# A change to a kernel

A Trainium2 kernel in raw Bass for eight cores. Each change is traced through the code before it is run; then its result is given, and at the end why.

## The inputs

From the reference program:

~~~python
kernel_name = 'mk_seq_postln_d1_jaxref_1024_c9778b'
def setup_inputs(seed: int = 0):
    np.random.seed(seed)
    _w = jnp.asarray
    def _L0_attn_setup():
        import jax, jax.numpy as jnp
        import numpy as np
        HEADS = 16
        DIM_HEAD = 64
        WINDOW = 128
        LOOK_BACKWARD = 1
        LOOK_FORWARD = 0
        THETA = 10000.0
        PAD_VALUE = -1
        def look_around(x, backward, forward, pad_value, axis):
            w = x.shape[axis]
            size = backward + forward + 1
            pads = [(0, 0)] * x.ndim
            pads[axis] = (backward, forward)
            p = jnp.pad(x, pads, constant_values=pad_value)
            segs = [jax.lax.slice_in_dim(p, s, s + w, axis=axis) for s in range(size)]
            return jnp.concatenate(segs, axis=axis + 1)
        def rotate_half(t):
            t1, t2 = jnp.split(t, 2, axis=-1)
            return jnp.concatenate([-t2, t1], axis=-1)
        key = jax.random.key(seed)
        k1, k2, k3 = jax.random.split(key, 3)
        dim = 1024
        x = jax.random.normal(k1, (4, 4096, dim), dtype=jnp.float32)
        W_qkv = jax.random.normal(k2, (dim, 3 * HEADS * DIM_HEAD), dtype=jnp.float32) * dim ** (-0.5)
        W_out = jax.random.normal(k3, (HEADS * DIM_HEAD, dim), dtype=jnp.float32) * (HEADS * DIM_HEAD) ** (-0.5)
        return {'x': x, 'W_qkv': W_qkv, 'W_out': W_out}
    _L0_attn_in = _L0_attn_setup()
    def _L0_ffn_setup():
        import jax, jax.numpy as jnp
        import numpy as np
        DIM = 1024
        HIDDEN = 3072
        SCALE = 1.0 / 127.0
        def _dequant(w_int, dtype):
            return w_int.astype(dtype) * jnp.asarray(SCALE, dtype)
        key = jax.random.key(seed)
        k_x, k_g, k_u, k_d = jax.random.split(key, 4)
        x = jax.random.normal(k_x, (4, 2048, DIM), dtype=jnp.float32)
        w_gate = jax.random.randint(k_g, (HIDDEN, DIM), -127, 128, dtype=jnp.int32)
        w_up = jax.random.randint(k_u, (HIDDEN, DIM), -127, 128, dtype=jnp.int32)
        w_down = jax.random.randint(k_d, (DIM, HIDDEN), -127, 128, dtype=jnp.int32)
        return {'x': x, 'w_gate': w_gate, 'w_up': w_up, 'w_down': w_down}
    _L0_ffn_in = _L0_ffn_setup()
    _d = {
        "L0_attn_x": _L0_attn_in["x"],
        "L0_attn_W_qkv": _L0_attn_in["W_qkv"],
        "L0_attn_W_out": _L0_attn_in["W_out"],
        "L0_ffn_w_gate": _L0_ffn_in["w_gate"],
        "L0_ffn_w_up": _L0_ffn_in["w_up"],
        "L0_ffn_w_down": _L0_ffn_in["w_down"],
    }
    _x0 = _d["L0_attn_x"]
    _d["L0_attn_x"] = jax.random.normal(jax.random.fold_in(jax.random.key(seed), 1), (16, 2048, 1024), dtype=_x0.dtype)
    del _x0
    return _d
~~~

## The kernel

This version passes the check below.

~~~python
import numpy as np
import ml_dtypes
import concourse.bass as bass
import concourse.mybir as mybir
from concourse.bass_utils import run_bass_kernel_spmd
from contextlib import ExitStack
F32 = mybir.dt.float32
F16 = mybir.dt.float16
BF16 = mybir.dt.bfloat16
I32 = mybir.dt.int32
AF = mybir.ActivationFunctionType
ALU = mybir.AluOpType
NCORES = 8
B, S, D = 16, 2048, 1024
H, DH, WS = 16, 64, 128
HID = 3072
SEQ_PER_CORE = B // NCORES
TOK = SEQ_PER_CORE * S
TILE = 512
NT = TOK // TILE
TPS = NT // SEQ_PER_CORE
WPT = TILE // WS
DC = D // 128
HC = HID // 128
NPAIR = 8
NQKV = 24
LEAD = 7
THETA = 10000.0
ESHIFT = 5.0
EPS = 1e-5
QKV_BANK = [0, 1, 2, 3] + [(4, 6, 7, 5)[i % 4] for i in range(20)]
D_BANK = [6, 7, 6, 7, 6, 7, 6, 7]
O_BANK = [[7, 6], [7, 6], [7, 6], [6, 7]]
def _host_tables():
    inv_freq = 1.0 / THETA ** (np.arange(0, DH, 2, dtype=np.float64) / DH)
    d_in_head = np.arange(128) % 64
    freq_p = inv_freq[d_in_head % 32]
    ang = np.arange(S, dtype=np.float64)[None, :] * freq_p[:, None]
    sign = np.where(d_in_head < 32, -1.0, 1.0)[:, None]
    cs = np.stack([np.cos(ang).reshape(128, TPS, TILE), (np.sin(ang) * sign).reshape(128, TPS, TILE)], axis=2)
    j = np.arange(128)[:, None]
    i = np.arange(128)[None, :]
    tabs = {
        "cs": np.ascontiguousarray(cs.transpose(1, 0, 2, 3).reshape(TPS, 128, 2 * TILE)).astype(np.float16),
        "mask": np.concatenate([(j >= i), (j <= i)], axis=1).astype(np.float16) * np.float16(65504.0),
        "id16": np.eye(128).astype(np.float16),
        "idbf": np.eye(128).astype(ml_dtypes.bfloat16),
    }
    consts = np.zeros((128, 8), dtype=np.float32)
    consts[:, 0] = -ESHIFT
    consts[:, 1] = 1.0 / 127.0
    consts[:, 2] = 1.0 / (127.0 * 127.0)
    consts[:, 3] = EPS
    consts[:, 4] = -0.5
    consts[:, 5] = DH ** (-0.5)
    tabs["consts"] = consts
    return tabs
def build_core_program():
    nc = bass.Bass("TRN2", target_bir_lowering=False)
    x_fm = nc.dram_tensor("x_fm", [SEQ_PER_CORE, D, S], F32, kind="ExternalInput").ap()
    x_tm = nc.dram_tensor("x_tm", [SEQ_PER_CORE, S, D], F32, kind="ExternalInput").ap()
    wqk_d = nc.dram_tensor("wqk_d", [16, 128, 1024], F32, kind="ExternalInput").ap()
    wv_d = nc.dram_tensor("wv_d", [8, 128, 1024], F32, kind="ExternalInput").ap()
    wo_d = nc.dram_tensor("wo_d", [8, 128, 1024], F32, kind="ExternalInput").ap()
    wgu_d = nc.dram_tensor("wgu_d", [HC, 128, 2048], I32, kind="ExternalInput").ap()
    wd_d = nc.dram_tensor("wd_d", [HC, 128, 1024], I32, kind="ExternalInput").ap()
    out_tm = nc.dram_tensor("out_tm", [SEQ_PER_CORE, S, D], F32, kind="ExternalOutput").ap()
    wqk_sc = nc.dram_tensor("wqk_sc", [16, 128, 1024], F16, kind="Internal").ap()
    wgu_sc = nc.dram_tensor("wgu_sc", [HC, 128, 2048], BF16, kind="Internal").ap()
    cst = {k: nc.inline_tensor(v, "c_" + k).ap() for k, v in _host_tables().items()}
    with ExitStack() as top:
        sb = lambda name, shape, dt: top.enter_context(nc.sbuf_tensor(name, shape, dt))
        consts = sb("consts", [128, 8], F32)
        mask = sb("mask", [128, 256], F16)
        id16 = sb("id16", [128, 128], F16)
        idbf = sb("idbf", [128, 128], BF16)
        cs = sb("cs", [128, 2 * TILE], F16)
        wv = sb("wv", [128, 8 * 1024], F16)
        wo = sb("wo", [128, 8 * 1024], F16)
        wd = sb("wd", [128, HC * 1024], BF16)
        gu = [sb(f"gu{i}", [128, 2048], BF16) for i in range(3)]
        qk = [sb(f"qk{i}", [128, 1024], F16) for i in range(3)]
        h_sb = sb("h_sb", [128, HC * TILE], BF16)
        x16 = sb("x16", [128, DC * TILE], F16)
        q_sb = sb("q_sb", [128, DC * TILE], F16)
        k_sb = sb("k_sb", [128, DC * 640], F16)
        vhat = sb("vhat", [128, 5 * 1040], F16)
        qraw = [sb(f"qraw{i}", [128, 1024], F16) for i in range(2)]
        rotb = [sb(f"rotb{i}", [128, 1024], F16) for i in range(2)]
        pt = [sb(f"pt{i}", [128, 1024], F16) for i in range(2)]
        attn_tm = sb("attn_tm", [128, 1024], F16)
        attn_fm = sb("attn_fm", [128, 1024], F16)
        xt = [sb(f"xt{i}", [128, 1024], F16) for i in range(2)]
        r1 = sb("r1", [128, 1024], F16)
        y_tm = sb("y_tm", [128, WPT * 1024], BF16)
        y_fm = sb("y_fm", [128, DC * TILE], BF16)
        r2 = [sb(f"r2_{i}", [128, 1024], F32) for i in range(2)]
        recb = sb("recb", [128, 8], F32)
        st1 = sb("st1", [128, 12], F32)
        ag1 = sb("ag1", [128, 2], F32)
        rs1 = sb("rs1", [128, 2], F32)
        st2 = sb("st2", [128, 12], F32)
        ag2 = sb("ag2", [128, 2], F32)
        rs2 = sb("rs2", [128, 2], F32)
        ps = lambda name, shape: top.enter_context(nc.psum_tensor(name, shape, F32))
        sc = ps("sc", [128, 2048])
        pvb = ps("pvb", [128, 1024])
        dn = ps("dn", [128, 1024])
        def bank(b):
            if b < 4:
                return sc[:, b * 512:(b + 1) * 512]
            if b < 6:
                return pvb[:, (b - 4) * 512:(b - 3) * 512]
            return dn[:, (b - 6) * 512:(b - 5) * 512]
        names = ["const", "tab", "ones", "x16", "wv", "wo", "wd0", "wd1", "qkc",
                 "qk_mm", "v_mm", "s_mm", "pv_mm", "t_mm", "o_mm", "ty_mm", "g_mm", "u_mm", "d_mm",
                 "qk_ev", "v_ev", "exp", "t_ev", "ty_ev", "silu", "ln1", "rstd1", "ln2", "rstd2",
                 "rope_c", "rope_s", "rope", "mask", "rec", "nrm", "r1", "bn1", "ag1", "y", "h",
                 "r2", "bn2", "ag2", "fin", "carry"]
        names += [f"{n}{i}" for n in ("gu_ld", "qk_ld", "qk1_ld") for i in range(3)]
        names += [f"{n}{i}" for n in ("rot", "xt_ld", "out_st") for i in range(2)]
        names += [f"q0_ld{i}" for i in range(16)]
        names += [f"gu_cv{i}" for i in range(12)]
        G = {n: top.enter_context(nc.semaphore("s_" + n)) for n in names}
        gu_ld = [G[f"gu_ld{i}"] for i in range(3)]
        qk_ld = [G[f"qk_ld{i}"] for i in range(3)]
        qk1_ld = [G[f"qk1_ld{i}"] for i in range(3)]
        rot = [G[f"rot{i}"] for i in range(2)]
        xt_ld = [G[f"xt_ld{i}"] for i in range(2)]
        out_st = [G[f"out_st{i}"] for i in range(2)]
        q0_ld = [G[f"q0_ld{i}"] for i in range(16)]
        a_sb = [pt[i].ap().bitcast(BF16)[:, 0:TILE] for i in range(2)]
        gu_cv = [G[f"gu_cv{i}"] for i in range(12)]
        h16 = h_sb.ap().bitcast(F16)
        q0_home = [h16[:, i * 1024:(i + 1) * 1024] for i in range(12)]
        q0_home += [gu[i // 2].ap().bitcast(F16)[:, (i % 2) * 1024:(i % 2 + 1) * 1024] for i in range(4)]
        k3 = k_sb.ap().rearrange("p (c n) -> p c n", c=DC)
        q3 = q_sb.ap().rearrange("p (c n) -> p c n", c=DC)
        y3 = y_fm.ap().rearrange("p (c n) -> p c n", c=DC)
        v4 = vhat.ap().rearrange("p (s h c) -> p s h c", s=5, h=H)
        pv3 = pvb.ap().rearrange("p (h c) -> p h c", h=8)
        tr16 = pvb.ap().bitcast(F16)[:, 0:1024]
        trbf = pvb.ap().bitcast(BF16)[:, 1024:2048]
        cosb = cs[:, 0:TILE].unsqueeze(1).broadcast_to([128, 2, TILE])
        sinb = cs[:, TILE:2 * TILE].unsqueeze(1).broadcast_to([128, 2, TILE])
        maskb = mask.ap().unsqueeze(1).broadcast_to([128, 4, 256])
        def rows_of(t, w):
            c0 = (t % TPS) * TILE + w * 128
            return t // TPS, c0, c0 + 128
        def on_tensor(e):
            def qkv(t, i):
                dst = bank(QKV_BANK[i])
                if i == 0:
                    e.wait_ge(G["x16"], 16 * 2 * (t + 1))
                if i == 5 and t:
                    e.wait_ge(G["r1"], 8 * (t - 1) + 7)
                if i == 6 and t:
                    e.wait_ge(G["r1"], 8 * (t - 1) + 8)
                if i >= 8:
                    if i - 4 < 16:
                        e.wait_ge(G["qk_ev"], 16 * t + i - 3)
                    else:
                        e.wait_ge(G["v_ev"], 8 * t + i - 19)
                if i < 16:
                    if t == 0:
                        wt = q0_home[i]
                        e.wait_ge(q0_ld[i], 16)
                    else:
                        n = 16 * (t - 1) + i
                        wt = qk[n % 3]
                        if t == 1:
                            e.wait_ge(qk1_ld[n % 3], 16 * (n // 3 + 1))
                        else:
                            e.wait_ge(qk_ld[n % 3], 16 * len(range(n % 3, n + 1, 3)) - 16 * len(range(n % 3, 16, 3)))
                    for dc in range(DC):
                        mm = e.matmul(out=dst, lhsT=wt[:, dc * 128:(dc + 1) * 128],
                                      rhs=x16[:, dc * TILE:(dc + 1) * TILE],
                                      start=(dc == 0), stop=(dc == DC - 1))
                    mm.then_inc(G["qk_mm"], 1)
                else:
                    w, half = (i - 16) // 2, i % 2
                    if t == 0 and i == 16:
                        e.wait_ge(G["wv"], 16 * 8)
                    for dc in range(DC):
                        mm = e.matmul(out=dst, lhsT=x16[:, dc * TILE + w * 128:dc * TILE + (w + 1) * 128],
                                      rhs=wv[:, dc * 1024 + half * 512:dc * 1024 + (half + 1) * 512],
                                      start=(dc == 0), stop=(dc == DC - 1))
                    mm.then_inc(G["v_mm"], 1)
            def scores(t, u):
                w, g = u // 4, u % 4
                sb0 = (u % 2) * 1024
                if u < 2 and t:
                    e.wait_ge(G["h"], 24 * t - 1 + u)
                for pp in range(2):
                    c = 2 * g + pp
                    for blk in range(2):
                        if blk == 0 and w == 0 and t % TPS == 0:
                            continue
                        for sub in range(2):
                            o0 = sb0 + sub * 512 + pp * 256 + blk * 128
                            k0 = c * 640 + (w + blk) * 128
                            q0 = c * TILE + w * 128
                            mm = e.matmul(out=sc[:, o0:o0 + 128],
                                          lhsT=k_sb[sub * 64:sub * 64 + 64, k0:k0 + 128],
                                          rhs=q_sb[sub * 64:sub * 64 + 64, q0:q0 + 128],
                                          start=True, stop=True)
                mm.then_inc(G["s_mm"], 1)
            def pv(t, p):
                e.wait_ge(G["mask"], 16 * t + 2 * p + 2)
                for u in (2 * p, 2 * p + 1):
                    w, g = u // 4, u % 4
                    for hh in range(4):
                        hd = 4 * g + hh
                        pc = (hh % 2) * 512 + (hh // 2) * 256
                        o0 = (u % 2) * 512 + hh * 128
                        for blk in range(2):
                            only = w == 0 and t % TPS == 0
                            if blk == 0 and only:
                                continue
                            mm = e.matmul(out=pvb[:, o0:o0 + 65],
                                          lhsT=pt[u % 2][:, pc + blk * 128:pc + (blk + 1) * 128],
                                          rhs=v4[:, w + blk, hd, :],
                                          start=(blk == 0 or only), stop=(blk == 1))
                mm.then_inc(G["pv_mm"], 1)
            def down(t, p, c0, c1):
                w, half = p // 2, p % 2
                if p == 0 and c0 == 0:
                    e.wait_ge(G["h"], 24 * (t + 1) - 4)
                    if t == 0:
                        e.wait_ge(G["wd0"], 16 * 12)
                        e.wait_ge(G["wd1"], 16 * 12)
                if p == 0 and c0 <= HC - 4 < c1:
                    late = True
                else:
                    late = False
                for hc in range(c0, c1):
                    if late and hc == HC - 4:
                        e.wait_ge(G["h"], 24 * (t + 1))
                    mm = e.matmul(out=bank(D_BANK[p]),
                                  lhsT=h_sb[:, hc * TILE + w * 128:hc * TILE + (w + 1) * 128],
                                  rhs=wd[:, hc * 1024 + half * 512:hc * 1024 + (half + 1) * 512],
                                  start=(hc == 0), stop=(hc == HC - 1))
                if c1 == HC:
                    mm.then_inc(G["d_mm"], 1)
            def d_bank_free(t, p):
                if t == NT:
                    if p >= 2:
                        e.wait_ge(G["r2"], 8 * (t - 1) + p - 1)
                    return
                if p == 2:
                    e.wait_ge(G["r2"], 8 * (t - 1) + 1)
                elif p >= 3:
                    e.wait_ge(G["r1"], 8 * t + {3: 1, 4: 2, 5: 3, 6: 4, 7: 5}[p])
            def transp(t, w):
                e.wait_ge(G["nrm"], 8 * t + 2 * w + 2)
                for dc in range(DC):
                    mm = e.transpose(out=tr16[:, dc * 128:(dc + 1) * 128],
                                     in_=attn_tm[:, dc * 128:(dc + 1) * 128], identity=id16[:])
                mm.then_inc(G["t_mm"], 1)
            def outp(t, w):
                e.wait_ge(G["t_ev"], 4 * t + w + 1)
                if t == 0 and w == 0:
                    e.wait_ge(G["wo"], 16 * 8)
                for half in range(2):
                    if t:
                        if w < 3:
                            e.wait_ge(G["r2"], 8 * (t - 1) + 2 * w + 2 + half)
                        elif half == 0:
                            e.wait_ge(G["r1"], 8 * t + 6)
                        else:
                            e.wait_ge(G["r2"], 8 * (t - 1) + 8)
                    elif w:
                        e.wait_ge(G["r1"], 8 * t + 2 * w - 1 + half if w < 3 else 8 * t + 6 - half)
                    for f in range(DC):
                        mm = e.matmul(out=bank(O_BANK[w][half]), lhsT=attn_fm[:, f * 128:(f + 1) * 128],
                                      rhs=wo[:, f * 1024 + half * 512:f * 1024 + (half + 1) * 512],
                                      start=(f == 0), stop=(f == DC - 1))
                    mm.then_inc(G["o_mm"], 1)
            def y_transp(t, w):
                e.wait_ge(G["y"], 4 * t + w + 1)
                for dc in range(DC):
                    mm = e.transpose(out=trbf[:, dc * 128:(dc + 1) * 128],
                                     in_=y_tm[:, w * 1024 + dc * 128:w * 1024 + (dc + 1) * 128],
                                     identity=idbf[:])
                mm.then_inc(G["ty_mm"], 1)
            def gate_up(t, hc):
                n = 24 * t + hc
                b0 = 2 * (hc % 2)
                if hc == 0:
                    e.wait_ge(G["ty_ev"], 4 * (t + 1))
                elif hc >= 2:
                    e.wait_ge(G["h"], n - 1)
                e.wait_ge(gu_ld[n % 3], 16 * (n // 3 + 1))
                for part in range(2):
                    for dc in range(DC):
                        mm = e.matmul(out=bank(b0 + part),
                                      lhsT=gu[n % 3][:, part * 1024 + dc * 128:part * 1024 + (dc + 1) * 128],
                                      rhs=y_fm[:, dc * TILE:(dc + 1) * TILE],
                                      start=(dc == 0), stop=(dc == DC - 1))
                    mm.then_inc(G["g_mm"] if part == 0 else G["u_mm"], 1)
            e.wait_ge(G["const"], 16 * 4)
            for i in range(NQKV):
                qkv(0, i)
            for t in range(NT + 1):
                prev = t - 1
                if t == NT:
                    for p in range(NPAIR):
                        d_bank_free(t, p)
                        down(prev, p, 0, HC)
                    break
                e.wait_ge(G["v_ev"], 8 * (t + 1))
                e.wait_ge(G["rope"], 8 * (t + 1))
                for p in range(NPAIR):
                    if p:
                        if p >= 3 and p % 2 == 1:
                            e.wait_ge(G["t_ev"], 4 * t + (p - 3) // 2 + 1)
                        elif p >= 4:
                            e.wait_ge(G["ty_ev"], 4 * t + (p - 4) // 2 + 1)
                        pv(t, p - 1)
                    scores(t, 2 * p)
                    if p == 0:
                        if t:
                            down(prev, 0, 0, HC // 2)
                        scores(t, 1)
                        if t:
                            down(prev, 0, HC // 2, HC)
                        continue
                    scores(t, 2 * p + 1)
                    if p % 2 == 0:
                        w = (p - 2) // 2
                        if t:
                            d_bank_free(t, p)
                            down(prev, p, 0, HC // 2)
                        transp(t, w)
                        if t:
                            down(prev, p, HC // 2, HC)
                        outp(t, w)
                    else:
                        if t:
                            d_bank_free(t, p)
                            down(prev, p, 0, HC)
                        if p >= 3:
                            y_transp(t, (p - 3) // 2)
                e.wait_ge(G["ty_ev"], 4 * t + 3)
                pv(t, 7)
                nxt = t + 1 < NT
                if nxt:
                    qkv(t + 1, 0)
                    qkv(t + 1, 1)
                transp(t, 3)
                if nxt:
                    qkv(t + 1, 2)
                outp(t, 3)
                if nxt:
                    qkv(t + 1, 3)
                    qkv(t + 1, 4)
                    qkv(t + 1, 5)
                y_transp(t, 3)
                if nxt:
                    qkv(t + 1, 6)
                for hc in range(HC):
                    gate_up(t, hc)
                    if nxt and LEAD + hc < NQKV:
                        qkv(t + 1, LEAD + hc)
        def on_scalar(e):
            def qkv_out(t, i):
                src = bank(QKV_BANK[i])
                if i < 16:
                    j = i // 2
                    e.wait_ge(G["qk_mm"], 16 * t + i + 1)
                    if i % 2 == 0 and 8 * t + j >= 2:
                        e.wait_ge(G["rope"], 8 * t + j - 1)
                    e.copy(out=qraw[j % 2][:, (i % 2) * 512:(i % 2 + 1) * 512], in_=src).then_inc(G["qk_ev"], 1)
                else:
                    w, half = (i - 16) // 2, i % 2
                    if t == 0 and i == 16:
                        e.wait_ge(G["ones"], 1)
                    e.wait_ge(G["v_mm"], 8 * t + i - 15)
                    e.copy(out=v4[:, 1 + w, 8 * half:8 * half + 8, 0:64],
                           in_=src.rearrange("p (h c) -> p h c", h=8)).then_inc(G["v_ev"], 1)
            def exp(t, u):
                sb0 = (u % 2) * 1024
                e.wait_ge(G["s_mm"], 16 * t + u + 1)
                if u < 4 and t % TPS == 0:
                    e.activation(out=pt[u % 2].ap().rearrange("p (x c) -> p x c", c=256)[:, :, 128:256],
                                 in_=sc[:, sb0:sb0 + 1024].rearrange("p (x c) -> p x c", c=256)[:, :, 128:256],
                                 func=AF.Exp, bias=consts[:, 0:1],
                                 scale=consts[:, 5:6]).then_inc(G["exp"], 1)
                else:
                    e.activation(out=pt[u % 2][:], in_=sc[:, sb0:sb0 + 1024], func=AF.Exp,
                                 bias=consts[:, 0:1], scale=consts[:, 5:6]).then_inc(G["exp"], 1)
            def t_out(t, w):
                e.wait_ge(G["t_mm"], 4 * t + w + 1)
                e.copy(out=attn_fm[:], in_=tr16).then_inc(G["t_ev"], 1)
            def ty_out(t, w):
                e.wait_ge(G["ty_mm"], 4 * t + w + 1)
                e.copy(out=y3[:, :, w * 128:(w + 1) * 128],
                       in_=trbf.rearrange("p (c n) -> p c n", c=DC)).then_inc(G["ty_ev"], 1)
            def rstd_1(t, w):
                n = 4 * t + w
                e.wait_ge(G["ag1"], n + 1)
                e.activation(out=rs1[:, 0:1], in_=ag1[:, 1:2], func=AF.Ln,
                             bias=consts[:, 3:4]).then_inc(G["ln1"], 1)
                e.wait_ge(G["ln1"], n + 1)
                e.activation(out=rs1[:, 1:2], in_=rs1[:, 0:1], func=AF.Exp,
                             scale=consts[:, 4:5]).then_inc(G["rstd1"], 1)
            def rstd_2(t, w):
                n = 4 * t + w
                e.wait_ge(G["ag2"], n + 1)
                e.activation(out=rs2[:, 0:1], in_=ag2[:, 1:2], func=AF.Ln,
                             bias=consts[:, 3:4]).then_inc(G["ln2"], 1)
                e.wait_ge(G["ln2"], n + 1)
                e.activation(out=rs2[:, 1:2], in_=rs2[:, 0:1], func=AF.Exp,
                             scale=consts[:, 4:5]).then_inc(G["rstd2"], 1)
            def silu(t, hc):
                n = 24 * t + hc
                e.wait_ge(G["g_mm"], n + 1)
                if n >= 2:
                    e.wait_ge(G["h"], n - 1)
                e.activation(out=a_sb[hc % 2], in_=bank(2 * (hc % 2)), func=AF.Silu,
                             scale=consts[:, 1:2]).then_inc(G["silu"], 1)
            e.wait_ge(G["const"], 16 * 4)
            for i in range(NQKV):
                qkv_out(0, i)
            for t in range(NT):
                nxt = t + 1 < NT
                for p in range(NPAIR):
                    exp(t, 2 * p)
                    exp(t, 2 * p + 1)
                    if p % 2 == 0 and p >= 2:
                        if t:
                            rstd_2(t - 1, (p - 2) // 2)
                        t_out(t, (p - 2) // 2)
                    elif p >= 3:
                        rstd_1(t, (p - 3) // 2)
                        ty_out(t, (p - 3) // 2)
                if nxt:
                    qkv_out(t + 1, 0)
                if t:
                    rstd_2(t - 1, 3)
                if nxt:
                    qkv_out(t + 1, 1)
                t_out(t, 3)
                if nxt:
                    qkv_out(t + 1, 2)
                    qkv_out(t + 1, 3)
                rstd_1(t, 3)
                if nxt:
                    qkv_out(t + 1, 4)
                    qkv_out(t + 1, 5)
                ty_out(t, 3)
                if nxt:
                    qkv_out(t + 1, 6)
                for hc in range(HC):
                    silu(t, hc)
                    if nxt and LEAD + hc < NQKV:
                        qkv_out(t + 1, LEAD + hc)
            for w in range(WPT):
                rstd_2(NT - 1, w)
        def on_vector(e):
            def rope_dst(j):
                if j < 4:
                    return k3[:, 2 * j:2 * j + 2, 128:640]
                return q3[:, 2 * j - 8:2 * j - 6, :]
            def rope_cos(t, j):
                if j == 0:
                    e.wait_ge(G["tab"], 16 * (t + 1))
                e.wait_ge(G["qk_ev"], 16 * t + 2 * j + 2)
                e.tensor_tensor(out=rope_dst(j), in0=qraw[j % 2].ap().rearrange("p (c n) -> p c n", c=2),
                                in1=cosb, op=ALU.mult).then_inc(G["rope_c"], 1)
            def rope_sin(t, j):
                n = 8 * t + j
                rb = rotb[j % 2].ap().rearrange("p (c n) -> p c n", c=2)
                e.wait_ge(rot[j % 2], 64 * (n // 2 + 1))
                e.tensor_tensor(out=rb, in0=rb, in1=sinb, op=ALU.mult).then_inc(G["rope_s"], 1)
                e.wait_ge(G["rope_s"], n + 1)
                e.tensor_tensor(out=rope_dst(j), in0=rope_dst(j), in1=rb, op=ALU.add).then_inc(G["rope"], 1)
            def mask_p(t, u):
                e.wait_ge(G["exp"], 16 * t + u + 1)
                p3 = pt[u % 2].ap().rearrange("p (x c) -> p x c", c=256)
                if u < 4 and t % TPS == 0:
                    e.tensor_tensor(out=p3[:, :, 128:256], in0=p3[:, :, 128:256], in1=maskb[:, :, 128:256],
                                    op=ALU.min).then_inc(G["mask"], 1)
                else:
                    e.tensor_tensor(out=p3, in0=p3, in1=maskb, op=ALU.min).then_inc(G["mask"], 1)
            def norm_p(t, p):
                n = 8 * t + p
                e.wait_ge(G["pv_mm"], n + 1)
                e.reciprocal(out=recb.ap().unsqueeze(2), in_=pv3[:, :, 64:65]).then_inc(G["rec"], 1)
                e.wait_ge(G["rec"], n + 1)
                half = p % 2
                e.tensor_tensor(out=attn_tm[:, half * 512:(half + 1) * 512].rearrange("p (h c) -> p h c", h=8),
                                in0=pv3[:, :, 0:64], in1=recb.ap().unsqueeze(2).broadcast_to([128, 8, 64]),
                                op=ALU.mult).then_inc(G["nrm"], 1)
            def res_1(t, w, half):
                n = 4 * t + w
                if half == 0:
                    e.wait_ge(xt_ld[n % 2], 16 * (n // 2 + 1))
                hs = slice(half * 512, (half + 1) * 512)
                e.wait_ge(G["o_mm"], 2 * n + half + 1)
                e.tensor_tensor(out=r1[:, hs], in0=bank(O_BANK[w][half]), in1=xt[n % 2][:, hs],
                                op=ALU.add).then_inc(G["r1"], 1)
                e.wait_ge(G["r1"], 2 * n + half + 1)
                e.bn_stats(out=st1[:, 6 * half:6 * half + 6], in_=r1[:, hs]).then_inc(G["bn1"], 1)
                if half == 1:
                    e.wait_ge(G["bn1"], 2 * n + 2)
                    e.bn_aggr(out=ag1[:], in_=st1[:]).then_inc(G["ag1"], 1)
            def y_norm(t, w):
                n = 4 * t + w
                e.wait_ge(G["rstd1"], n + 1)
                e.tensor_scalar(out=y_tm[:, w * 1024:(w + 1) * 1024], in0=r1[:], scalar1=ag1[:, 0:1],
                                scalar2=rs1[:, 1:2], op0=ALU.subtract, op1=ALU.mult).then_inc(G["y"], 1)
            def res_2(t, p):
                w, half = p // 2, p % 2
                n = 4 * t + w
                hs = slice(half * 512, (half + 1) * 512)
                if half == 0 and n >= 2:
                    e.wait_ge(out_st[n % 2], 16 * (n // 2))
                e.wait_ge(G["d_mm"], 8 * t + p + 1)
                e.scalar_tensor_tensor(out=r2[n % 2][:, hs], in0=bank(D_BANK[p]), scalar=consts[:, 2:3],
                                       in1=y_tm[:, w * 1024 + half * 512:w * 1024 + (half + 1) * 512],
                                       op0=ALU.mult, op1=ALU.add).then_inc(G["r2"], 1)
                e.wait_ge(G["r2"], 8 * t + p + 1)
                e.bn_stats(out=st2[:, 6 * half:6 * half + 6], in_=r2[n % 2][:, hs]).then_inc(G["bn2"], 1)
                if half == 1:
                    e.wait_ge(G["bn2"], 2 * n + 2)
                    e.bn_aggr(out=ag2[:], in_=st2[:]).then_inc(G["ag2"], 1)
            def final(t, w):
                n = 4 * t + w
                e.wait_ge(G["rstd2"], n + 1)
                e.tensor_scalar(out=r2[n % 2][:], in0=r2[n % 2][:], scalar1=ag2[:, 0:1],
                                scalar2=rs2[:, 1:2], op0=ALU.subtract, op1=ALU.mult).then_inc(G["fin"], 1)
            def h_mul(t, hc):
                n = 24 * t + hc
                e.wait_ge(G["silu"], n + 1)
                e.wait_ge(G["u_mm"], n + 1)
                e.tensor_tensor(out=h_sb[:, hc * TILE:(hc + 1) * TILE], in0=a_sb[hc % 2],
                                in1=bank(2 * (hc % 2) + 1), op=ALU.mult).then_inc(G["h"], 1)
            for j in range(8):
                rope_cos(0, j)
                rope_sin(0, j)
            for t in range(NT):
                nxt = t + 1 < NT
                for p in range(NPAIR):
                    if p >= 3 and p % 2 == 1:
                        res_1(t, (p - 3) // 2, 1)
                    if p:
                        norm_p(t, p - 1)
                    mask_p(t, 2 * p)
                    mask_p(t, 2 * p + 1)
                    if p == 4 and (t + 1) % TPS:
                        e.tensor_copy(out=k3[:, :, 0:128], in_=k3[:, :, 512:640]).then_inc(G["carry"], 1)
                        e.tensor_copy(out=vhat[:, 0:1040], in_=vhat[:, 4160:5200]).then_inc(G["carry"], 1)
                    if p % 2 == 0 and p >= 2 and t:
                        final(t - 1, (p - 2) // 2)
                    if p >= 3 and p % 2 == 1:
                        y_norm(t, (p - 3) // 2)
                    if t:
                        res_2(t - 1, p)
                    if p % 2 == 0 and p >= 2:
                        res_1(t, (p - 2) // 2, 0)
                norm_p(t, 7)
                if nxt:
                    rope_cos(t + 1, 0)
                if t:
                    final(t - 1, 3)
                res_1(t, 3, 0)
                if nxt:
                    rope_sin(t + 1, 0)
                res_1(t, 3, 1)
                y_norm(t, 3)
                if nxt:
                    rope_cos(t + 1, 1)
                    rope_sin(t + 1, 1)
                for hc in range(HC):
                    h_mul(t, hc)
                    if not nxt:
                        continue
                    if hc == 0:
                        rope_cos(t + 1, 2)
                        rope_sin(t + 1, 2)
                    elif hc % 2 == 1 and hc <= 9:
                        rope_cos(t + 1, (hc + 5) // 2)
                    elif hc % 2 == 0 and hc <= 10:
                        rope_sin(t + 1, (hc + 4) // 2)
            for p in range(NPAIR):
                res_2(NT - 1, p)
                if p % 2 == 1:
                    final(NT - 1, p // 2)
        def on_gpsimd(e):
            def x16_load(t):
                s, c0 = t // TPS, (t % TPS) * TILE
                for k in range(2):
                    e.dma_start(out=x16.ap().rearrange("p (c n) -> p c n", c=DC)[:, 4 * k:4 * k + 4, :],
                                in_=x_fm[s, 512 * k:512 * (k + 1), c0:c0 + TILE].rearrange(
                                    "(c p) n -> p c n", p=128)).then_inc(G["x16"], 16)
            def xt_load(n):
                s, a, b = rows_of(n // 4, n % 4)
                if n >= 2:
                    e.wait_ge(G["r1"], 2 * (n - 1))
                e.dma_start(out=xt[n % 2][:], in_=x_tm[s, a:b, :]).then_inc(xt_ld[n % 2], 16)
            def gu_conv(hc):
                e.dma_start(out=wgu_sc[hc], in_=wgu_d[hc]).then_inc(gu_cv[hc // 2], 16)
            def qk_first(i):
                if i >= 3:
                    e.wait_ge(G["qk_mm"], 16 + i - 2)
                e.dma_start(out=qk[i % 3][:], in_=wqk_d[i]).then_inc(qk1_ld[i % 3], 16)
            e.memset(vhat[:], 1.0).then_inc(G["ones"], 1)
            x16_load(0)
            for i in range(16):
                e.dma_start(out=q0_home[i], in_=wqk_d[i]).then_inc(q0_ld[i], 16)
            for dc in range(DC):
                e.dma_start(out=wv[:, dc * 1024:(dc + 1) * 1024], in_=wv_d[dc]).then_inc(G["wv"], 16)
            xt_load(0)
            xt_load(1)
            for dc in range(DC):
                e.dma_start(out=wo[:, dc * 1024:(dc + 1) * 1024], in_=wo_d[dc]).then_inc(G["wo"], 16)
            for i in range(3):
                qk_first(i)
            for hc in range(6):
                gu_conv(hc)
            e.wait_ge(G["v_mm"], 8)
            x16_load(1)
            for hc in range(6, 9):
                gu_conv(hc)
            xt_load(2)
            for hc in range(9, 12):
                gu_conv(hc)
            xt_load(3)
            for i in range(3, 16):
                if i - 3 < 12:
                    gu_conv(12 + i - 3)
                qk_first(i)
            for hc in range(HC):
                e.dma_start(out=wd[:, hc * 1024:(hc + 1) * 1024],
                            in_=wd_d[hc]).then_inc(G["wd0"] if hc < 12 else G["wd1"], 16)
            for i in range(16):
                e.dma_start(out=wqk_sc[i], in_=wqk_d[i]).then_inc(G["qkc"], 16)
            for t in range(1, NT):
                if t + 1 < NT:
                    e.wait_ge(G["v_mm"], 8 * (t + 1))
                    x16_load(t + 1)
                for w in range(WPT):
                    xt_load(4 * t + w)
        def on_sync(e):
            def rotate(t, j):
                e.wait_ge(G["qk_ev"], 16 * t + 2 * j + 2)
                for r0 in (0, 64):
                    e.dma_start(out=rotb[j % 2][r0:r0 + 32, :],
                                in_=qraw[j % 2][r0 + 32:r0 + 64, :]).then_inc(rot[j % 2], 16)
                    e.dma_start(out=rotb[j % 2][r0 + 32:r0 + 64, :],
                                in_=qraw[j % 2][r0:r0 + 32, :]).then_inc(rot[j % 2], 16)
            def tab_load(t):
                if t:
                    e.wait_ge(G["rope"], 8 * t)
                e.dma_start(out=cs[:], in_=cst["cs"][t % TPS]).then_inc(G["tab"], 16)
            def gu_load(n):
                if n >= HC * NT:
                    return
                if n >= 3:
                    e.wait_ge(G["u_mm"], n - 2)
                else:
                    e.wait_ge(G["qk_mm"], 16)
                if n < HC and n % 2 == 0:
                    e.wait_ge(gu_cv[n // 2], 16 * 2)
                e.dma_start(out=gu[n % 3][:], in_=wgu_sc[n % HC]).then_inc(gu_ld[n % 3], 16)
            def qk_load(n):
                if n < 16 or n >= 16 * (NT - 1):
                    return
                if n == 16:
                    e.wait_ge(G["qkc"], 16 * 16)
                e.wait_ge(G["qk_mm"], 16 + n - 2)
                e.dma_start(out=qk[n % 3][:], in_=wqk_sc[n % 16]).then_inc(qk_ld[n % 3], 16)
            def store(t, w):
                n = 4 * t + w
                s, a, b = rows_of(t, w)
                e.wait_ge(G["fin"], n + 1)
                e.dma_start(out=out_tm[s, a:b, :], in_=r2[n % 2][:]).then_inc(out_st[n % 2], 16)
            e.dma_start(out=consts[:], in_=cst["consts"]).then_inc(G["const"], 16)
            e.dma_start(out=mask[:], in_=cst["mask"]).then_inc(G["const"], 16)
            e.dma_start(out=id16[:], in_=cst["id16"]).then_inc(G["const"], 16)
            e.dma_start(out=idbf[:], in_=cst["idbf"]).then_inc(G["const"], 16)
            tab_load(0)
            for j in range(8):
                rotate(0, j)
            for t in range(NT):
                nxt = t + 1 < NT
                if nxt:
                    tab_load(t + 1)
                if t == 0:
                    for n in range(3):
                        gu_load(n)
                if t:
                    for w in range(WPT):
                        store(t - 1, w)
                if nxt:
                    for i in range(LEAD):
                        if i % 2 == 1:
                            rotate(t + 1, i // 2)
                        qk_load(16 * t + i + 3)
                for hc in range(HC):
                    gu_load(24 * t + hc + 3)
                    i = LEAD + hc
                    if nxt and i < 16:
                        if i % 2 == 1:
                            rotate(t + 1, i // 2)
                        qk_load(16 * t + i + 3)
            for w in range(WPT):
                store(NT - 1, w)
            e.wait_ge(out_st[0], 16 * 2 * NT)
            e.wait_ge(out_st[1], 16 * 2 * NT)
        with nc.Block("layer") as blk:
            blk.tensor(on_tensor)
            blk.scalar(on_scalar)
            blk.vector(on_vector)
            blk.gpsimd(on_gpsimd)
            blk.sync(on_sync)
        nc.all_engine_barrier()
    return nc
_NC_CACHE = {}
def _get_program():
    if "nc" not in _NC_CACHE:
        _NC_CACHE["nc"] = build_core_program()
    return _NC_CACHE["nc"]
def stage_weights(L0_attn_W_qkv, L0_attn_W_out, L0_ffn_w_gate, L0_ffn_w_up,
                  L0_ffn_w_down):
    w_qkv = np.asarray(L0_attn_W_qkv, dtype=np.float32)
    w_out = np.asarray(L0_attn_W_out, dtype=np.float32)
    wg = np.asarray(L0_ffn_w_gate, dtype=np.int32)
    wu = np.asarray(L0_ffn_w_up, dtype=np.int32)
    wd = np.asarray(L0_ffn_w_down, dtype=np.int32)
    by_col = lambda a, n: a.reshape(8, 128, n, 128).transpose(2, 1, 0, 3).reshape(n, 128, 1024)
    wqk = np.concatenate([by_col(w_qkv[:, 1024:2048], 8), by_col(w_qkv[:, 0:1024], 8)], axis=0)
    wgu = np.concatenate([by_col(wg.T, HC), by_col(wu.T, HC)], axis=2)
    return {"wqk_d": np.ascontiguousarray(wqk),
            "wv_d": np.ascontiguousarray(w_qkv[:, 2048:3072].reshape(8, 128, 1024)),
            "wo_d": np.ascontiguousarray(w_out.reshape(8, 128, 1024)),
            "wgu_d": np.ascontiguousarray(wgu),
            "wd_d": np.ascontiguousarray(wd.T.reshape(HC, 128, 1024))}
def kernel(L0_attn_x, L0_attn_W_qkv, L0_attn_W_out, L0_ffn_w_gate, L0_ffn_w_up,
           L0_ffn_w_down):
    x = np.ascontiguousarray(np.asarray(L0_attn_x, dtype=np.float32))
    wmap = stage_weights(L0_attn_W_qkv, L0_attn_W_out, L0_ffn_w_gate,
                         L0_ffn_w_up, L0_ffn_w_down)
    nc = _get_program()
    in_maps = []
    for c in range(NCORES):
        xc = x[c * SEQ_PER_CORE:(c + 1) * SEQ_PER_CORE]
        m = {"x_fm": np.ascontiguousarray(xc.transpose(0, 2, 1)), "x_tm": np.ascontiguousarray(xc)}
        m.update(wmap)
        in_maps.append(m)
    res = run_bass_kernel_spmd(nc, in_maps, core_ids=list(range(NCORES)))
    out = np.empty((B, S, D), dtype=np.float32)
    for c in range(NCORES):
        out[c * SEQ_PER_CORE:(c + 1) * SEQ_PER_CORE] = res.results[c]["out_tm"]
    return out
if __name__ == "__main__":
    nc = build_core_program()
    print("built ok, n_inst =", nc.n_instructions())
~~~

## The check

Each version is built for the chip and then run in the instruction-level simulator with its race detector on. The run must end, and the outputs must be finite and agree with the reference within bounds. A version can fail by a data race, a semaphore race, a deadlock, NaN or inf, wrong values, a read of memory that it has not written, or a refusal by the build. The simulator fills memory that was never written with NaN and refuses most reads of bytes that still belong to an earlier tile. The race detector takes semaphore waits and drains, with what follows from them, as order. Queue order serves between TensorE's matmuls and transposes, except in the row-tile case below; on another engine it does not order a compute instruction's write after an earlier compute instruction's read, whatever the distance. It also counts as data races, when nothing orders them, two engines on one PSUM bank and 32-partition quadrant, reads included; two matmuls from different row tiles of one tiling mode into one bank and quadrant; and two Pool instructions in which different Q7 cores both read or both write the same 16 partitions, the cores being counted from each operand's start partition. A wait on an engine's compute instruction covers its earlier compute instructions. Most reads of SBUF or PSUM bytes last written under another tensor's name are refused, padding included.

## Change 1, to the kernel above

~~~diff
--- before.py
+++ after.py
@@ -112,15 +112,15 @@
             if b < 6:
                 return pvb[:, (b - 4) * 512:(b - 3) * 512]
             return dn[:, (b - 6) * 512:(b - 5) * 512]
-        names = ["const", "tab", "ones", "x16", "wv", "wo", "wd0", "wd1", "qkc",
+        names = ["const", "tab", "ones", "x16", "wv", "wo", "wd", "qkc",
                  "qk_mm", "v_mm", "s_mm", "pv_mm", "t_mm", "o_mm", "ty_mm", "g_mm", "u_mm", "d_mm",
                  "qk_ev", "v_ev", "exp", "t_ev", "ty_ev", "silu", "ln1", "rstd1", "ln2", "rstd2",
                  "rope_c", "rope_s", "rope", "mask", "rec", "nrm", "r1", "bn1", "ag1", "y", "h",
                  "r2", "bn2", "ag2", "fin", "carry"]
-        names += [f"{n}{i}" for n in ("gu_ld", "qk_ld", "qk1_ld") for i in range(3)]
+        names += [f"{n}{i}" for n in ("gu_ld", "gu0_ld", "qk_ld", "qk1_ld") for i in range(3)]
         names += [f"{n}{i}" for n in ("rot", "xt_ld", "out_st") for i in range(2)]
         names += [f"q0_ld{i}" for i in range(16)]
-        names += [f"gu_cv{i}" for i in range(12)]
+        names += [f"gu_cv{i}" for i in range(12)] + [f"g0_ld{i}" for i in range(12)]
         G = {n: top.enter_context(nc.semaphore("s_" + n)) for n in names}
         gu_ld = [G[f"gu_ld{i}"] for i in range(3)]
         qk_ld = [G[f"qk_ld{i}"] for i in range(3)]
@@ -130,10 +130,13 @@
         out_st = [G[f"out_st{i}"] for i in range(2)]
         q0_ld = [G[f"q0_ld{i}"] for i in range(16)]
         a_sb = [pt[i].ap().bitcast(BF16)[:, 0:TILE] for i in range(2)]
+        gu0_ld = [G[f"gu0_ld{i}"] for i in range(3)]
+        g0_ld = [G[f"g0_ld{i}"] for i in range(12)]
         gu_cv = [G[f"gu_cv{i}"] for i in range(12)]
         h16 = h_sb.ap().bitcast(F16)
         q0_home = [h16[:, i * 1024:(i + 1) * 1024] for i in range(12)]
         q0_home += [gu[i // 2].ap().bitcast(F16)[:, (i % 2) * 1024:(i % 2 + 1) * 1024] for i in range(4)]
+        g0_home = [wd[:, i * 2048:(i + 1) * 2048] for i in range(12)]
         k3 = k_sb.ap().rearrange("p (c n) -> p c n", c=DC)
         q3 = q_sb.ap().rearrange("p (c n) -> p c n", c=DC)
         y3 = y_fm.ap().rearrange("p (c n) -> p c n", c=DC)
@@ -168,10 +171,10 @@
                     else:
                         n = 16 * (t - 1) + i
                         wt = qk[n % 3]
-                        if t == 1:
+                        if t <= 2:
                             e.wait_ge(qk1_ld[n % 3], 16 * (n // 3 + 1))
                         else:
-                            e.wait_ge(qk_ld[n % 3], 16 * len(range(n % 3, n + 1, 3)) - 16 * len(range(n % 3, 16, 3)))
+                            e.wait_ge(qk_ld[n % 3], 16 * len(range(n % 3, n + 1, 3)) - 16 * len(range(n % 3, 32, 3)))
                     for dc in range(DC):
                         mm = e.matmul(out=dst, lhsT=wt[:, dc * 128:(dc + 1) * 128],
                                       rhs=x16[:, dc * TILE:(dc + 1) * TILE],
@@ -227,8 +230,7 @@
                 if p == 0 and c0 == 0:
                     e.wait_ge(G["h"], 24 * (t + 1) - 4)
                     if t == 0:
-                        e.wait_ge(G["wd0"], 16 * 12)
-                        e.wait_ge(G["wd1"], 16 * 12)
+                        e.wait_ge(G["wd"], 16 * HC)
                 if p == 0 and c0 <= HC - 4 < c1:
                     late = True
                 else:
@@ -290,11 +292,19 @@
                     e.wait_ge(G["ty_ev"], 4 * (t + 1))
                 elif hc >= 2:
                     e.wait_ge(G["h"], n - 1)
-                e.wait_ge(gu_ld[n % 3], 16 * (n // 3 + 1))
+                if n < 12:
+                    wt = g0_home[n]
+                    e.wait_ge(g0_ld[n], 16)
+                elif n < HC:
+                    wt = gu[n % 3]
+                    e.wait_ge(gu0_ld[n % 3], 16 * (n // 3 - 3))
+                else:
+                    wt = gu[n % 3]
+                    e.wait_ge(gu_ld[n % 3], 16 * (n // 3 - 7))
                 for part in range(2):
                     for dc in range(DC):
                         mm = e.matmul(out=bank(b0 + part),
-                                      lhsT=gu[n % 3][:, part * 1024 + dc * 128:part * 1024 + (dc + 1) * 128],
+                                      lhsT=wt[:, part * 1024 + dc * 128:part * 1024 + (dc + 1) * 128],
                                       rhs=y_fm[:, dc * TILE:(dc + 1) * TILE],
                                       start=(dc == 0), stop=(dc == DC - 1))
                     mm.then_inc(G["g_mm"] if part == 0 else G["u_mm"], 1)
@@ -601,10 +611,18 @@
                 e.dma_start(out=xt[n % 2][:], in_=x_tm[s, a:b, :]).then_inc(xt_ld[n % 2], 16)
             def gu_conv(hc):
                 e.dma_start(out=wgu_sc[hc], in_=wgu_d[hc]).then_inc(gu_cv[hc // 2], 16)
-            def qk_first(i):
-                if i >= 3:
-                    e.wait_ge(G["qk_mm"], 16 + i - 2)
-                e.dma_start(out=qk[i % 3][:], in_=wqk_d[i]).then_inc(qk1_ld[i % 3], 16)
+            def qk_first(t, i):
+                n = 16 * (t - 1) + i
+                if n >= 3:
+                    e.wait_ge(G["qk_mm"], 16 + n - 2)
+                e.dma_start(out=qk[n % 3][:], in_=wqk_d[i]).then_inc(qk1_ld[n % 3], 16)
+            def gu_first(n):
+                if n >= 15:
+                    e.wait_ge(G["u_mm"], n - 2)
+                e.dma_start(out=gu[n % 3][:], in_=wgu_d[n]).then_inc(gu0_ld[n % 3], 16)
+            def wd_load(i):
+                e.wait_ge(G["u_mm"], i // 2 + 1)
+                e.dma_start(out=wd[:, i * 1024:(i + 1) * 1024], in_=wd_d[i]).then_inc(G["wd"], 16)
             e.memset(vhat[:], 1.0).then_inc(G["ones"], 1)
             x16_load(0)
             for i in range(16):
@@ -616,32 +634,56 @@
             for dc in range(DC):
                 e.dma_start(out=wo[:, dc * 1024:(dc + 1) * 1024], in_=wo_d[dc]).then_inc(G["wo"], 16)
             for i in range(3):
-                qk_first(i)
-            for hc in range(6):
-                gu_conv(hc)
+                qk_first(1, i)
+            for hc in range(4):
+                e.dma_start(out=g0_home[hc], in_=wgu_d[hc]).then_inc(g0_ld[hc], 16)
             e.wait_ge(G["v_mm"], 8)
             x16_load(1)
-            for hc in range(6, 9):
-                gu_conv(hc)
+            for hc in range(4, 8):
+                e.dma_start(out=g0_home[hc], in_=wgu_d[hc]).then_inc(g0_ld[hc], 16)
             xt_load(2)
-            for hc in range(9, 12):
-                gu_conv(hc)
+            for hc in range(8, 12):
+                e.dma_start(out=g0_home[hc], in_=wgu_d[hc]).then_inc(g0_ld[hc], 16)
             xt_load(3)
-            for i in range(3, 16):
-                if i - 3 < 12:
-                    gu_conv(12 + i - 3)
-                qk_first(i)
-            for hc in range(HC):
-                e.dma_start(out=wd[:, hc * 1024:(hc + 1) * 1024],
-                            in_=wd_d[hc]).then_inc(G["wd0"] if hc < 12 else G["wd1"], 16)
-            for i in range(16):
-                e.dma_start(out=wqk_sc[i], in_=wqk_d[i]).then_inc(G["qkc"], 16)
+            for n in range(12, 15):
+                gu_first(n)
+            for i in range(3, 8):
+                qk_first(1, i)
+            for hc in range(12):
+                wd_load(2 * hc)
+                if 8 + hc < 16:
+                    qk_first(1, 8 + hc)
+                wd_load(2 * hc + 1)
+            for n in range(15, HC):
+                gu_first(n)
             for t in range(1, NT):
+                xt_load(4 * t)
+                xt_load(4 * t + 1)
+                if t == 1:
+                    for p in range(NPAIR):
+                        e.wait_ge(G["s_mm"], 16 + 2 * p + 1)
+                        for hc in range(3 * p, 3 * p + 3):
+                            gu_conv(hc)
+                        if p in (5, 7):
+                            xt_load(4 + (p - 1) // 2)
+                    e.wait_ge(G["v_mm"], 16)
+                    x16_load(2)
+                    for i in range(16):
+                        qk_first(2, i)
+                    continue
                 if t + 1 < NT:
                     e.wait_ge(G["v_mm"], 8 * (t + 1))
                     x16_load(t + 1)
-                for w in range(WPT):
-                    xt_load(4 * t + w)
+                if t == 2:
+                    for i in range(16):
+                        e.wait_ge(G["s_mm"], 32 + i + 1)
+                        e.dma_start(out=wqk_sc[i], in_=wqk_d[i]).then_inc(G["qkc"], 16)
+                        if i == 10:
+                            xt_load(10)
+                    xt_load(11)
+                    continue
+                xt_load(4 * t + 2)
+                xt_load(4 * t + 3)
         def on_sync(e):
             def rotate(t, j):
                 e.wait_ge(G["qk_ev"], 16 * t + 2 * j + 2)
@@ -655,19 +697,16 @@
                     e.wait_ge(G["rope"], 8 * t)
                 e.dma_start(out=cs[:], in_=cst["cs"][t % TPS]).then_inc(G["tab"], 16)
             def gu_load(n):
-                if n >= HC * NT:
+                if n < HC or n >= HC * NT:
                     return
-                if n >= 3:
-                    e.wait_ge(G["u_mm"], n - 2)
-                else:
-                    e.wait_ge(G["qk_mm"], 16)
-                if n < HC and n % 2 == 0:
-                    e.wait_ge(gu_cv[n // 2], 16 * 2)
+                e.wait_ge(G["u_mm"], n - 2)
+                if n < 2 * HC and n % 2 == 0:
+                    e.wait_ge(gu_cv[(n - HC) // 2], 16 * 2)
                 e.dma_start(out=gu[n % 3][:], in_=wgu_sc[n % HC]).then_inc(gu_ld[n % 3], 16)
             def qk_load(n):
-                if n < 16 or n >= 16 * (NT - 1):
+                if n < 32 or n >= 16 * (NT - 1):
                     return
-                if n == 16:
+                if n == 32:
                     e.wait_ge(G["qkc"], 16 * 16)
                 e.wait_ge(G["qk_mm"], 16 + n - 2)
                 e.dma_start(out=qk[n % 3][:], in_=wqk_sc[n % 16]).then_inc(qk_ld[n % 3], 16)
@@ -687,9 +726,6 @@
                 nxt = t + 1 < NT
                 if nxt:
                     tab_load(t + 1)
-                if t == 0:
-                    for n in range(3):
-                        gu_load(n)
                 if t:
                     for w in range(WPT):
                         store(t - 1, w)
~~~

### Trace

1. The diff, in order:
   - Semaphores: `wd0`/`wd1` become `wd`; `gu0_ld0..2` and `g0_ld0..11` are new.
   - `g0_home[i]` is a view of `wd`, 2048 columns per slot, 12 slots.
   - `qkv`: `qk1_ld` now serves t = 1 and 2; the `qk_ld` threshold subtracts range 32.
   - `down`: waits `wd` at 16*24.
   - `gate_up`: weights come from `g0_home` for n < 12, from `gu` with `gu0_ld` for n = 12..23, then from `gu` with `gu_ld`.
   - Pool: `qk_first(t, i)`, `gu_first`, `wd_load`; conversions to `wgu_sc` move to t = 1 behind `s_mm`, and those to `wqk_sc` move to t = 2 behind `s_mm`.
   - Sync: `gu_load` starts at n = 24, `qk_load` at n = 32, and the first three `gu_load` calls are gone.

2. Semaphores and space. About 15 semaphores are added and one removed. The list totals a little over one hundred, under the 256 that the Trainium skill's overview gives. No SBUF tensor is added. `g0_home[11]` ends at column 24576 = HC*1024, inside `wd`. The loads cast int32 to bf16 from Pool, and the Trainium skill's DMA page gives casting to that engine. Closed.

3. Does `g0_home` get overwritten by `wd_load` before its readers finish? `wd_load(i)` writes columns i*1024 onward, slot i//2, after `e.wait_ge(G["u_mm"], i // 2 + 1)`. For i = 0 and 1 that is `u_mm` 1, for i = 14 it is 8, for i = 23 it is 12. `u_mm` value k+1 comes with the last matmul of `gate_up(0, k)`, which reads slot k. That matmul followed a wait on `g0_ld[k]`, so the first write of the slot is ordered too. `down` waits for all 24 loads (384). Closed.

4. `gu_first(12)` and `(13)` write `gu[0]` and `gu[1]`, which held q0 homes 12..15, and carry no wait of their own. Pool has passed `e.wait_ge(G["v_mm"], 8)`, which follows qkv(0, 23). Tensor matmuls complete in program order, so the readers (qkv(0, 12..15)) are done, and those had waited on the `q0_ld` semaphores. `gu_first(15)` waits `u_mm` 13, hence `gate_up(0, 12)`; n = 23 waits 21, hence `gate_up(0, 20)`. Thresholds: n = 12 gives 16, n = 15 gives 32, n = 23 gives 16*4. For n = 24, `gu_ld[0]` needs 16*(8-7) = 16. No two loads on one semaphore are in flight together, because the second follows the consumer of the first. Closed.

5. `qk_first` slots. For t = 2, i = 0: n = 16, slot 1, wait `qk_mm` 30, so qkv(1, 13) (n = 13, slot 1) has finished. The consumer waits `qk1_ld[1]` at 16*6, and loads n = 1, 4, 7, 10, 13, 16 are six. For n = 31 the wait is 16*11, and slot 1 has eleven loads. At t = 3, n = 32, slot 2: range(2, 33, 3) has 11 entries and range(2, 32, 3) has 10, leaving 16. Correct.

6. Does the Pool order block t = 0? `wd_load(0)` waits `u_mm` 1, from `gate_up(0, 0)`, which on Tensor follows qkv(1, 6). `qk_first(1, 0..7)` are issued before it. At trip hc = 7, `wd_load(14)` waits `u_mm` 8, then `qk_first(1, 15)` waits `qk_mm` 29. Tensor reaches `gate_up(0, 7)` after qkv(1, 13), whose load was issued at trip hc = 5. qkv(1, 15) comes after `gate_up(0, 8)`. No cycle.

7. Does the later `wgu_sc` conversion block Sync? At t = 0, hc = 21, `gu_load(24)` waits `gu_cv[0]` 32. Pool issues those conversions after `s_mm` 17, from `scores(1, 0)`. That needs `rope` 16, hence `rotate(1, 7)`, which Sync issued at hc = 8. It also needs `h` 23, from t = 0 weights loaded by Pool. `gu_load(26)` waits `gu_cv[1]`, whose hc = 3 conversion follows `s_mm` 19, from `scores(1, 2)`. This comes before any wait on `out_st`. Closed: Sync passes.

8. Does the later `wqk_sc` conversion block Sync in the same way? `qk_load(16 * t + i + 3)` is called with t = 1, i = LEAD + hc. Argument 32 is reached at i = 13, hc = 6. The guard `if n < 32 or n >= 16 * (NT - 1)` lets it through (112 is the upper bound). Then `if n == 32: e.wait_ge(G["qkc"], 16 * 16)` needs all sixteen copies.

9. The only increments of `qkc` are in the Pool branch `t == 2`, each behind `e.wait_ge(G["s_mm"], 32 + i + 1)`: 33 for the first copy, 48 for the last. `s_mm` 33 is the mark of `scores(2, 0)`. On Tensor that stands after all 24 `gate_up(1, hc)` and after `e.wait_ge(G["rope"], 24)`.

10. What has Sync issued when it stops at t = 1, hc = 6? The `gu_load` calls up to 24 + 6 + 3 = 33, and `rotate(2, 0..6)`; `rotate(2, 6)` goes with i = 13, just before the blocked call. Still behind it are `gu_load(34)` from hc = 7 and `rotate(2, 7)` from i = 15. No other queue issues either. `gate_up(1, 10)` (n = 34, slot 1) waits `gu_ld[1]` at 16*(11-7) = 64. Loads in slot 1 so far are n = 25, 28, 31: 48. Tensor stops there.

11. The cycle: Sync waits on `qkc`, Pool on `s_mm` 33, Tensor on `gu_ld[1]` 64, and that load sits behind Sync's wait. A second arm runs through `rope` 24: `rope_sin(2, 7)` needs `rot[1]` from the unissued `rotate(2, 7)`. In the earlier code the same wait at t = 0 was met by copies that Pool issued with no `s_mm` wait, after the t = 1 loads, so no such loop existed.

12. Can Pool get to the t = 2 branch and find `s_mm` already at 33? `s_mm` holds 32 after t = 1, from sixteen score units in each of two tiles. Only `scores(2, 0)` adds the next one. The loop depends on no timing.

13. Remaining: `xt_load(10)` waits `r1` 18 and `xt_load(11)` waits `r1` 20; both would be reached in time, but lie past the stall.

14. Weighing: buffer reuse, counts and casts in steps 2 to 6 are ordered, and no race shows before the stall. The wait at n = 32 is unsatisfiable on every schedule. The forecast is a hang in the second tile's feed-forward phase.

Verdict before the run: it deadlocks (chance of passing: 2 in 100).

### Result

The version deadlocked.

~~~text
DeadlockException: Deadlock detected!
simulate(): machine quiescent with 5 timeline(s) still parked — deadlock:
  Core 0: PE waits for SP, SP waits for PL, PL waits for PE.
  Core 0: PE is stuck at I-2284 (EventSemaphore, just before kernel.py:306): s_gu_ld1 (Sem145) is 48 and must be >= 64. SP I-14697 (DMACopy, kernel.py:705) would add 16, but comes 5 instructions after I-14692, where SP is stuck; 52 more instructions would add to it.
  Core 0: SP is stuck at I-14692 (EventSemaphore, just before kernel.py:712): s_qkc (Sem107) is 0 and must be >= 256. PL I-14446 (DMACopy, kernel.py:680) would add 16, but comes 4 instructions after I-14442, where PL is stuck; 15 more instructions would add to it.
  Core 0: PL is stuck at I-14442 (EventSemaphore, just before kernel.py:604): s_v_mm (Sem109) is 17 and must be >= 24. PE I-2309 (Matmult, kernel.py:188) would add 1, but comes 25 instructions after I-2284, where PE is stuck; 46 more instructions would add to it.
  Core 0: ACT is stuck at I-10619 (EventSemaphore, just before kernel.py:430): s_g_mm (Sem115) is 34 and must be >= 35. PE I-2292 (Matmult, kernel.py:306) would add 1, but comes 8 instructions after I-2284, where PE is stuck; 157 more instructions would add to it.
  Core 0: DVE is stuck at I-12416 (EventSemaphore, just before kernel.py:547): s_silu (Sem123) is 34 and must be >= 35. ACT I-10621 (Activation, kernel.py:430) would add 1, but comes 2 instructions after I-10619, where ACT is stuck; 157 more instructions would add to it.
~~~

## Trying a fix

Steps 8 to 11 found it: `s_qkc` 0 of 256 is Sync's wait for load 32, and `s_gu_ld1` 48 of 64 is Tensor's. Pool stands at `s_v_mm` 17 of 24, before `x16_load(3)`, ahead of step 9's `s_mm` 33. Loads 32..34 must move into t = 2.

~~~diff
--- before.py
+++ after.py
@@ -704,6 +704,6 @@
                     e.wait_ge(gu_cv[(n - HC) // 2], 16 * 2)
                 e.dma_start(out=gu[n % 3][:], in_=wgu_sc[n % HC]).then_inc(gu_ld[n % 3], 16)
-            def qk_load(n):
-                if n < 32 or n >= 16 * (NT - 1):
+            def qk_load(n, lo=35):
+                if n < lo or n >= 16 * (NT - 1):
                     return
                 if n == 32:
@@ -729,4 +729,7 @@
                 if t:
                     for w in range(WPT):
+                        if t == 2 and w == 3:
+                            for n in range(32, 35):
+                                qk_load(n, 32)
                         store(t - 1, w)
                 if nxt:
~~~

Sync now finishes t = 1, and waits for `qkc` after `store(1, 2)`. Stores 0 and 1 must precede it, since `res_2(1, 4)` and `res_2(1, 6)` gate the later scores; `store(1, 3)` must follow, since `final(1, 3)` stands behind `rope_cos(3, 0)`, which needs loads 32 and 33. The `qk_ld` counts and the `qk_mm` guards stay. The risk is a hidden fault in t = 2 or later; the recount found none. Chance of passing: 93 in 100.

The patched version passed the check.

The run passed, as forecast, so the check met no second fault in t = 2 or later; the patched version was not run on a chip. The patch cures the cycle and keeps the change. It gives up asking for loads 32..34 during tile 1. "Loads 32..34 must move into t = 2" is too strong: Pool could load these slots directly from `wqk_d`, as `qk_first` does for the earlier tiles (not run).

## Why change 1 failed

The deciding rule is in the code and the message: a wait's increments must not depend on work queued behind it on the same in-order queue. Before the change, Pool's copies into `wqk_sc` had no gate on a later tile's scores and stood ahead of the `v_mm` waits before `x16_load(2)` and `x16_load(3)`, so Sync's early wait was harmless. The semaphore cycle does not depend on timing, so a chip would hang too (not run).

The trace in hindsight. The trace's verdict was right. Steps 8 to 10 decided it; their hc = 6, their `qkc` wait and their n = 34 agree with the message. Step 11 is false in "Pool on `s_mm` 33": Pool stops earlier, at the `v_mm` wait before `x16_load(3)`. That wait also depends on Tensor, so the cycle stands, and the `s_mm` 33 wait, three instructions later, would have held as well. The result bears out step 7: Sync did get past the `gu_cv` waits of t = 0.

To carry over. When an instruction that another queue waits for is moved behind further waits, find the consumer's wait on its in-order queue and list what is queued after it. Then check whether the producer's gates, all of them in queue order, need any of that work, directly or through another engine.
